# A change to a kernel

A Trainium2 kernel in raw Bass. Each change is traced through the code before it is run; then its result is given, and at the end why.

## The reference

~~~python
import numpy as np
import jax
import jax.numpy as jnp
def _softmax(x, axis=-1):
    return jax.nn.softmax(x, axis=axis)
def _gelu(x):
    return jax.nn.gelu(x, approximate=True)
def _silu(x):
    return jax.nn.silu(x)
def _sigmoid(x):
    return jax.nn.sigmoid(x)
def _layernorm(x, axis=-1, eps=1e-05):
    m = jnp.mean(x, axis=axis, keepdims=True)
    v = jnp.var(x, axis=axis, keepdims=True)
    return (x - m) / jnp.sqrt(v + eps)
def _scatter_add(tgt, idx, src, axis=0):
    return tgt.at[idx].add(src)
def _segment_sum(src, seg, n):
    return jax.ops.segment_sum(src, seg, n)
kernel_name = 'mk_rec_standalone_d1_rec_r8_252215'
def setup_inputs(seed: int=0):
    np.random.seed(seed)
    _w = jnp.asarray
    def _rec_inputs():
        import jax
        import jax.numpy as jnp
        _rk = jax.random.key(seed)
        r_x = -0.000123307 + 1.00004 * jax.random.normal(jax.random.fold_in(_rk, 1), (512, 40, 128), jnp.float32)
        return r_x
    r_x = _rec_inputs()
    def _L0_rec_setup():
        import jax, jax.numpy as jnp
        import numpy as np
        NUM_FEAT = 40
        EMBED_DIM = 128
        BATCH = 256
        _I, _J = np.triu_indices(NUM_FEAT, k=1)
        PAIR_I = jnp.asarray(_I, dtype=jnp.int32)
        PAIR_J = jnp.asarray(_J, dtype=jnp.int32)
        key = jax.random.key(seed)
        k1, k2 = jax.random.split(key)
        x = jax.random.normal(k1, (BATCH, NUM_FEAT, EMBED_DIM), dtype=jnp.float32)
        W = jax.random.normal(k2, (EMBED_DIM, EMBED_DIM), dtype=jnp.float32) * (1.0 / np.sqrt(EMBED_DIM))
        return {'x': x, 'W': W}
    _L0_rec_all = _L0_rec_setup()
    _L0_rec_in = {k: v for k, v in _L0_rec_all.items() if k in ('W',)}
    del _L0_rec_all
    return {'r_x': r_x, 'L0_rec_W': _L0_rec_in['W']}
def reference(r_x, L0_rec_W):
    import jax
    import jax.numpy as jnp
    def _L0_rec_ref(x, W):
        import jax, jax.numpy as jnp
        import numpy as np
        NUM_FEAT = 40
        EMBED_DIM = 128
        BATCH = 256
        _I, _J = np.triu_indices(NUM_FEAT, k=1)
        PAIR_I = jnp.asarray(_I, dtype=jnp.int32)
        PAIR_J = jnp.asarray(_J, dtype=jnp.int32)
        proj = jnp.einsum('bnd,ed->bne', x, W)
        out = proj[:, PAIR_I, :] * proj[:, PAIR_J, :]
        return out
    y = _L0_rec_ref(r_x, L0_rec_W)
    return y
_drawn_inputs = setup_inputs
def setup_inputs(seed=0):
    import zlib
    import numpy as np
    out = dict(_drawn_inputs(seed))
    spreads = {}
    factors = {}
    for name, (base, spread) in spreads.items():
        noise = np.random.default_rng([zlib.crc32(name.encode()), seed]).standard_normal(out[name].shape)
        drawn = base * np.exp(spread * noise) if base else spread * noise
        out[name] = jnp.asarray(drawn.astype(out[name].dtype))
    for name, factor in factors.items():
        out[name] = (out[name] * factor).astype(out[name].dtype)
    return out
~~~

## The kernel

This version passes the check below.

~~~python
import numpy as np
import concourse.bass as bass
from concourse import mybir
from contextlib import ExitStack
P = 128
FEATURES = 40
DIM = 128
PAIRS = FEATURES * (FEATURES - 1) // 2
FIRST_PAIR = [i * (FEATURES - 1) - i * (i - 1) // 2 for i in range(FEATURES)]
GROUP = 2
BANK_FEATURES = 2048 // (4 * DIM)
GROUPS = FEATURES // GROUP
FIRST_LOADS = [(36, 40), (28, 36), (0, 28)]
SLOTS = 3
CHUNK = 78
CHUNKS = PAIRS // CHUNK
assert CHUNKS * CHUNK == PAIRS
assert GROUPS * GROUP == FEATURES and GROUPS % 2 == 0 and GROUP <= BANK_FEATURES
def group_range(group):
    return FEATURES - (group + 1) * GROUP, FEATURES - group * GROUP
def group_of(i):
    return (FEATURES - 1 - i) // GROUP
def chunk_range(k):
    return PAIRS - (k + 1) * CHUNK, PAIRS - k * CHUNK
def chunk_rows(low, high):
    rows = []
    for i in reversed(range(FEATURES - 1)):
        a, b = max(low, FIRST_PAIR[i]), min(high, FIRST_PAIR[i + 1])
        if a < b:
            rows.append((i, i + 1 + a - FIRST_PAIR[i], b - a, a - low))
    return rows
def pairwise_products(nc, x, w, out):
    fp32 = mybir.dt.float32
    ALU = mybir.AluOpType
    tiles = x.shape[0] // P
    assert x.shape[0] == tiles * P and 2 <= tiles <= 4
    with ExitStack() as ctx:
        def sbuf(name, shape):
            return ctx.enter_context(nc.sbuf_tensor(name, shape, fp32))
        def psum(name, shape):
            return ctx.enter_context(nc.psum_tensor(name, shape, fp32))
        def sem(name):
            return ctx.enter_context(nc.semaphore(name))
        feats = sbuf("feats", [P, tiles, FEATURES, DIM])
        products = [sbuf(f"products{s}", [P, CHUNK, DIM]) for s in range(SLOTS)]
        x_turned = [sbuf(f"x_turned{k}", [DIM, GROUP, P]) for k in range(2)]
        w_in = sbuf("w_in", [DIM, DIM])
        w_turned = sbuf("w_turned", [DIM, DIM])
        identity = sbuf("identity", [P, P])
        turned_ps = [psum(f"turned_ps{k}", [DIM, BANK_FEATURES, P]) for k in range(2)]
        proj_ps = [psum(f"proj_ps{k}", [P, BANK_FEATURES, DIM]) for k in range(2)]
        w_ps = psum("w_ps", [DIM, DIM])
        w_loaded = sem("w_loaded")
        first_loaded = [sem(f"first_loaded{k}") for k in range(len(FIRST_LOADS))]
        tiles_loaded = sem("tiles_loaded")
        identity_zeroed = sem("identity_zeroed")
        identity_made = sem("identity_made")
        w_in_ps = sem("w_in_ps")
        w_ready = sem("w_ready")
        group_turned = sem("group_turned")
        x_turned_ready = sem("x_turned_ready")
        group_projected = sem("group_projected")
        proj_ready = sem("proj_ready")
        chunk_ready = sem("chunk_ready")
        stored = [sem(f"stored{s}") for s in range(SLOTS)]
        block = ctx.enter_context(nc.Block())
        @block.sync
        def _(sp):
            for k, (a, b) in enumerate(FIRST_LOADS):
                sp.dma_start(feats[:, 0, a:b, :], x[0:P, a:b, :]).then_inc(first_loaded[k], 16)
            for tile in range(1, tiles):
                sp.dma_start(feats[:, tile, :, :], x[tile * P:(tile + 1) * P, :, :]).then_inc(tiles_loaded, 16)
            for tile in range(tiles):
                for k in range(CHUNKS):
                    low, high = chunk_range(k)
                    c = tile * CHUNKS + k
                    sp.wait_ge(chunk_ready, c + 1)
                    sp.dma_start(out[tile * P:(tile + 1) * P, low:high, :],
                                 products[c % SLOTS][:, :, :]).then_inc(stored[c % SLOTS], 16)
            for slot in range(SLOTS):
                sp.wait_ge(stored[slot], 16 * len(range(slot, tiles * CHUNKS, SLOTS)))
        @block.gpsimd
        def _(pool):
            pool.memset(identity[:, :], 0.0).then_inc(identity_zeroed, 1)
            pool.wait_ge(identity_zeroed, 1)
            pool.affine_select(out=identity[:, :], in_=identity[:, :], compare_op=ALU.not_equal, fill=1.0,
                               base=0, pattern=[[-1, P]], channel_multiplier=1).then_inc(identity_made, 1)
        @block.tensor
        def _(pe):
            def turn(tile, group):
                a, b = group_range(group)
                for n in range(a, b):
                    last = pe.transpose(turned_ps[group % 2][:, n - a, :], feats[:, tile, n, :], identity[:, :])
                last.then_inc(group_turned, 1)
            def project(before, group):
                pe.wait_ge(x_turned_ready, before + (group + 1))
                if group >= 2:
                    pe.wait_ge(proj_ready, before + (group - 1))
                for k in range(GROUP):
                    last = pe.matmul(proj_ps[group % 2][:, k, :], x_turned[group % 2][:, k, :], w_turned[:, :],
                                     start=True, stop=True)
                last.then_inc(group_projected, 1)
            def last_banks_left(before):
                pe.wait_ge(proj_ready, before + GROUPS)
            pe.wait_ge(identity_made, 1)
            pe.wait_ge(w_loaded, 16)
            pe.transpose(w_ps[:, :], w_in[:, :], identity[:, :]).then_inc(w_in_ps, 1)
            starts = {group_of(b - 1): k for k, (a, b) in enumerate(FIRST_LOADS)}
            pe.wait_ge(first_loaded[0], 16)
            turn(0, 0)
            pe.wait_ge(w_ready, 1)
            for group in range(1, GROUPS):
                if group in starts:
                    pe.wait_ge(first_loaded[starts[group]], 16)
                turn(0, group)
                project(0, group - 1)
            project(0, GROUPS - 1)
            last_banks_left(0)
            pe.wait_ge(tiles_loaded, 16 * (tiles - 1))
            for tile in range(1, tiles):
                turn(tile, 0)
                for group in range(1, GROUPS):
                    turn(tile, group)
                    project(tile * GROUPS, group - 1)
                project(tile * GROUPS, GROUPS - 1)
                last_banks_left(tile * GROUPS)
        @block.scalar
        def _(act):
            act.dma_start(w_in[:, :], w).then_inc(w_loaded, 16)
            act.wait_ge(w_in_ps, 1)
            act.copy(w_turned[:, :], w_ps[:, :]).then_inc(w_ready, 1)
            def carry_turned(tile, group):
                act.wait_ge(group_turned, tile * GROUPS + group + 1)
                act.copy(x_turned[group % 2][:, :, :], turned_ps[group % 2][:, 0:GROUP, :]).then_inc(x_turned_ready, 1)
            def carry_projected(tile, group):
                a, b = group_range(group)
                act.wait_ge(group_projected, tile * GROUPS + group + 1)
                act.copy(feats[:, tile, a:b, :], proj_ps[group % 2][:, 0:GROUP, :]).then_inc(proj_ready, 1)
            for tile in range(tiles):
                carry_turned(tile, 0)
                for group in range(1, GROUPS):
                    carry_turned(tile, group)
                    carry_projected(tile, group - 1)
                carry_projected(tile, GROUPS - 1)
        @block.vector
        def _(dve):
            for tile in range(tiles):
                seen = 0
                for k in range(CHUNKS):
                    c = tile * CHUNKS + k
                    if c >= SLOTS:
                        dve.wait_ge(stored[c % SLOTS], 16 * (c // SLOTS))
                    for i, j, count, place in chunk_rows(*chunk_range(k)):
                        if group_of(i) >= seen:
                            seen = group_of(i) + 1
                            dve.wait_ge(proj_ready, tile * GROUPS + seen)
                        last = dve.tensor_tensor(
                            products[c % SLOTS][:, place:place + count, :],
                            feats[:, tile, i:i + 1, :].broadcast_to([P, count, DIM]),
                            feats[:, tile, j:j + count, :], ALU.mult)
                    last.then_inc(chunk_ready, 1)
_INS = ["r_x", "L0_rec_W"]
def kernel(**inputs):
    import concourse.bacc as _bacc
    from concourse.bass_utils import run_bass_kernel_spmd as _run
    nc = _bacc.Bacc("TRN2", target_bir_lowering=False, num_devices=1)
    arrays, args = {}, []
    for name in _INS:
        a = np.ascontiguousarray(inputs[name])
        arrays[f"in_{name}_dram"] = a
        args.append(nc.dram_tensor(f"in_{name}_dram", a.shape, mybir.dt.from_np(a.dtype), kind="ExternalInput").ap())
    shape = (inputs["r_x"].shape[0], PAIRS, DIM)
    args.append(nc.dram_tensor("out_dram", shape, mybir.dt.float32, kind="ExternalOutput").ap())
    pairwise_products(nc, *args)
    r = _run(nc, [arrays], core_ids=[0])
    return r.results[0]["out_dram"]
~~~

## The check

Each version is built for the chip and then run in the instruction-level simulator with its race detector on. The run must end, and the outputs must be finite and agree with the reference within bounds. A version can fail by a data race, a semaphore race, a deadlock, NaN or inf, wrong values, a read of memory that it has not written, or a refusal by the build. The simulator fills memory that was never written with NaN and refuses most reads of bytes that still belong to an earlier tile.

## Change 1, to the kernel above

~~~diff
--- before.py
+++ after.py
@@ -11,17 +11,34 @@
 BANK_FEATURES = 2048 // (4 * DIM)
 GROUPS = FEATURES // GROUP
 FIRST_LOADS = [(36, 40), (28, 36), (0, 28)]
+ROOM = 248
+ROWS = ROOM + 4 * FEATURES
 SLOTS = 3
-CHUNK = 78
-CHUNKS = PAIRS // CHUNK
-assert CHUNKS * CHUNK == PAIRS
+CHUNK = [78, 87, 98, 112]
+FIRST_ROW = [[14, 170, 92], [201, 114, 27], [230, 132, 34], [20, 256, 144]]
+CHUNKS = [-(-PAIRS // size) for size in CHUNK]
+def slots_overlap_only_old_chunks():
+    spans = [(FIRST_ROW[tile][k % SLOTS], FIRST_ROW[tile][k % SLOTS] + CHUNK[tile], tile)
+             for tile in range(len(CHUNK)) for k in range(CHUNKS[tile])]
+    for c, (a, b, tile) in enumerate(spans):
+        if a < 0 or b > ROOM + tile * FEATURES:
+            return False
+        if any(a < to and start < b for start, to, _ in spans[max(0, c - SLOTS + 1):c]):
+            return False
+    return True
+assert slots_overlap_only_old_chunks()
 assert GROUPS * GROUP == FEATURES and GROUPS % 2 == 0 and GROUP <= BANK_FEATURES
 def group_range(group):
     return FEATURES - (group + 1) * GROUP, FEATURES - group * GROUP
 def group_of(i):
     return (FEATURES - 1 - i) // GROUP
-def chunk_range(k):
-    return PAIRS - (k + 1) * CHUNK, PAIRS - k * CHUNK
+def chunk_range(tile, k):
+    return max(0, PAIRS - (k + 1) * CHUNK[tile]), PAIRS - k * CHUNK[tile]
+def chunk_number(tile, k):
+    return sum(CHUNKS[:tile]) + k
+def slot_rows(tile, k, place, count):
+    row = FIRST_ROW[tile][k % SLOTS] + place
+    return slice(row, row + count)
 def chunk_rows(low, high):
     rows = []
     for i in reversed(range(FEATURES - 1)):
@@ -33,7 +50,7 @@
     fp32 = mybir.dt.float32
     ALU = mybir.AluOpType
     tiles = x.shape[0] // P
-    assert x.shape[0] == tiles * P and 2 <= tiles <= 4
+    assert x.shape[0] == tiles * P and tiles == len(CHUNK)
     with ExitStack() as ctx:
         def sbuf(name, shape):
             return ctx.enter_context(nc.sbuf_tensor(name, shape, fp32))
@@ -41,8 +58,9 @@
             return ctx.enter_context(nc.psum_tensor(name, shape, fp32))
         def sem(name):
             return ctx.enter_context(nc.semaphore(name))
-        feats = sbuf("feats", [P, tiles, FEATURES, DIM])
-        products = [sbuf(f"products{s}", [P, CHUNK, DIM]) for s in range(SLOTS)]
+        rows = sbuf("rows", [P, ROWS, DIM])
+        def feats(tile, a, b):
+            return rows[:, ROOM + tile * FEATURES + a:ROOM + tile * FEATURES + b, :]
         x_turned = [sbuf(f"x_turned{k}", [DIM, GROUP, P]) for k in range(2)]
         w_in = sbuf("w_in", [DIM, DIM])
         w_turned = sbuf("w_turned", [DIM, DIM])
@@ -67,18 +85,19 @@
         @block.sync
         def _(sp):
             for k, (a, b) in enumerate(FIRST_LOADS):
-                sp.dma_start(feats[:, 0, a:b, :], x[0:P, a:b, :]).then_inc(first_loaded[k], 16)
+                sp.dma_start(feats(0, a, b), x[0:P, a:b, :]).then_inc(first_loaded[k], 16)
             for tile in range(1, tiles):
-                sp.dma_start(feats[:, tile, :, :], x[tile * P:(tile + 1) * P, :, :]).then_inc(tiles_loaded, 16)
+                sp.dma_start(feats(tile, 0, FEATURES),
+                             x[tile * P:(tile + 1) * P, :, :]).then_inc(tiles_loaded, 16)
             for tile in range(tiles):
-                for k in range(CHUNKS):
-                    low, high = chunk_range(k)
-                    c = tile * CHUNKS + k
+                for k in range(CHUNKS[tile]):
+                    low, high = chunk_range(tile, k)
+                    c = chunk_number(tile, k)
                     sp.wait_ge(chunk_ready, c + 1)
                     sp.dma_start(out[tile * P:(tile + 1) * P, low:high, :],
-                                 products[c % SLOTS][:, :, :]).then_inc(stored[c % SLOTS], 16)
+                                 rows[:, slot_rows(tile, k, 0, high - low), :]).then_inc(stored[c % SLOTS], 16)
             for slot in range(SLOTS):
-                sp.wait_ge(stored[slot], 16 * len(range(slot, tiles * CHUNKS, SLOTS)))
+                sp.wait_ge(stored[slot], 16 * len(range(slot, sum(CHUNKS), SLOTS)))
         @block.gpsimd
         def _(pool):
             pool.memset(identity[:, :], 0.0).then_inc(identity_zeroed, 1)
@@ -90,7 +109,7 @@
             def turn(tile, group):
                 a, b = group_range(group)
                 for n in range(a, b):
-                    last = pe.transpose(turned_ps[group % 2][:, n - a, :], feats[:, tile, n, :], identity[:, :])
+                    last = pe.transpose(turned_ps[group % 2][:, n - a, :], feats(tile, n, n + 1)[:, 0, :], identity[:, :])
                 last.then_inc(group_turned, 1)
             def project(before, group):
                 pe.wait_ge(x_turned_ready, before + (group + 1))
@@ -135,7 +154,7 @@
             def carry_projected(tile, group):
                 a, b = group_range(group)
                 act.wait_ge(group_projected, tile * GROUPS + group + 1)
-                act.copy(feats[:, tile, a:b, :], proj_ps[group % 2][:, 0:GROUP, :]).then_inc(proj_ready, 1)
+                act.copy(feats(tile, a, b), proj_ps[group % 2][:, 0:GROUP, :]).then_inc(proj_ready, 1)
             for tile in range(tiles):
                 carry_turned(tile, 0)
                 for group in range(1, GROUPS):
@@ -146,18 +165,20 @@
         def _(dve):
             for tile in range(tiles):
                 seen = 0
-                for k in range(CHUNKS):
-                    c = tile * CHUNKS + k
+                for k in range(CHUNKS[tile]):
+                    c = chunk_number(tile, k)
                     if c >= SLOTS:
                         dve.wait_ge(stored[c % SLOTS], 16 * (c // SLOTS))
-                    for i, j, count, place in chunk_rows(*chunk_range(k)):
+                    if k == 0 and tile > 0:
+                        dve.wait_ge(chunk_ready, c)
+                    for i, j, count, place in chunk_rows(*chunk_range(tile, k)):
                         if group_of(i) >= seen:
                             seen = group_of(i) + 1
                             dve.wait_ge(proj_ready, tile * GROUPS + seen)
                         last = dve.tensor_tensor(
-                            products[c % SLOTS][:, place:place + count, :],
-                            feats[:, tile, i:i + 1, :].broadcast_to([P, count, DIM]),
-                            feats[:, tile, j:j + count, :], ALU.mult)
+                            rows[:, slot_rows(tile, k, place, count), :],
+                            feats(tile, i, i + 1).broadcast_to([P, count, DIM]),
+                            feats(tile, j, j + count), ALU.mult)
                     last.then_inc(chunk_ready, 1)
 _INS = ["r_x", "L0_rec_W"]
 def kernel(**inputs):
~~~

### Trace

1. The hunks in order.
 - Constants: `ROOM = 248`, `ROWS = 408`; `CHUNK`, `FIRST_ROW` and `CHUNKS` are now per tile; a build-time assert is added.
 - `chunk_range(tile, k)` clips at 0. `chunk_number` and `slot_rows` are new.
 - The tile assert becomes `tiles == len(CHUNK)`.
 - `feats` and three `products` buffers become one `rows` [P, 408, 128], and `feats` becomes a function returning a slice.
 - SP: loads go to `feats(...)`, stores read `rows`, and final counts use `sum(CHUNKS)`.
 - PE: the transpose operand is `feats(tile, n, n + 1)[:, 0, :]`.
 - ACT: the copy destination is `feats(tile, a, b)`.
 - DVE: new chunk numbers, a new wait on `chunk_ready` at a tile's first chunk, and operands in `rows`.

2. Counts. `PAIRS` is 780. `CHUNKS` is 10, 9, 8, 7: 780/78 = 10, 87·9 = 783, 98·8 = 784, 112·7 = 784. The sum is 34. Chunks 0-9 belong to tile 0, 10-18 to tile 1, 19-26 to tile 2, 27-33 to tile 3. With 512 samples `tiles` is 4, so the assert holds.

3. Space, since little is left. `rows`: 408·512 = 208896 bytes per partition. `x_turned`: 2·2·512 = 2048. `w_in`, `w_turned`, `identity`: 3·512 = 1536. The total is 212480. The Trainium skill's SBUF page gives 224 KiB active less 16 KiB for DMA descriptor scratch, about 208 KiB, which is 212992. So 512 bytes remain. The old total was 81920 + 119808 + 3584 = 205312. It fits by the printed numbers, unless the builder holds more than 512 bytes of its own, which the code does not show.

4. Layout. `feats` of tiles 0 to 3 sit at rows 248-288, 288-328, 328-368, 368-408. Slots by `k % 3`:
 - tile 0: [14,92), [170,248), [92,170); ceiling 248.
 - tile 1: [201,288), [114,201), [27,114); ceiling 288.
 - tile 2: [230,328), [132,230), [34,132); ceiling 328.
 - tile 3: [20,132), [256,368), [144,256); ceiling 368.
 Every end is within `ROOM + tile * FEATURES`, so no chunk of a tile touches its own features or a later tile's. Thus the early loads of tiles 1-3 and ACT's writes ahead of DVE meet no product of the current or earlier tiles.

5. Does the assert hold at tile borders? It compares each span with the two before it. Chunk 10 [201,288) against 9 [14,92) and 8 [92,170): clear. Chunk 11 [114,201) against 10 and 9: clear. Chunk 19 [230,328) against 18 [27,114) and 17 [114,201): clear. Chunk 20 [132,230) against 19 and 18: clear. Chunk 27 [20,132) against 26 [132,230) and 25 [230,328): clear. Chunk 28 [256,368) against 27 and 26: clear. Chunk 29 [144,256) against 28 and 27: clear. Inside a tile the three slots do not overlap. The build goes past the assert.

6. Rows go by `k % SLOTS`, semaphores by `c % SLOTS`. In tile 1, c = k + 10, so they differ. Can a chunk overwrite rows still being stored? The line is `dve.wait_ge(stored[c % SLOTS], 16 * (c // SLOTS))`. For c = 19: `stored[1] >= 96`, stores 1, 4, 7, 10, 13, 16; chunk 16 (k = 6) is the last in [201,288). For c = 20: `stored[2] >= 96`, ending at 17, last in [114,201). For c = 21: `stored[0] >= 112`, seven stores ending at 18, last in [27,114). In general chunk c waits for c-3, and c-1 and c-2 earlier waited for c-4 and c-5, so every chunk up to c-3 is stored. Step 5 covers c-1 and c-2. The mismatch is harmless.

7. Can increments from two stores mix on one `stored` semaphore? The skill's DMA page warns that two DMAs in flight on one semaphore can fill a count early. Store c needs `chunk_ready >= c + 1`, and DVE writes chunk c only after `stored` shows c-3 complete. One store per semaphore is in flight. The final waits are `range(slot, 34, 3)`: 12, 11, 11 stores, matching chunks 0-33.

8. Old features overwritten: chunk 10 writes [248,288), features of tile 0. Who else uses them?
 - DVE's own reads: `if k == 0 and tile > 0: dve.wait_ge(chunk_ready, c)` with c = 10 waits for all ten increments. Each sits on the last multiply of a chunk, and the PSUM page calls VectorE's queue strict FIFO. The reads are finished.
 - ACT writes and PE reads: tile 0's last row is i = 0, group 19, so DVE has passed `proj_ready >= 20`. That follows `group_projected`, then `x_turned_ready`, then `group_turned`, which the transposes raise; PE had waited on the loads.
 Chunk 19 takes rows up to 328 after `chunk_ready >= 19`; chunk 28 takes [328,368) after the wait at chunk 27. Both follow the same chain, with `proj_ready` at 40 and 60.

9. Could the new wait hang? Only DVE increments `chunk_ready`, and chunks 0 to c-1 precede chunk c on its queue, so value c is reached without chunk c. The `stored` wait before it needs only c-3's store, which SP issues on `chunk_ready >= c - 2`. No cycle. SP also reads the semaphore, but nothing clears it.

10. Ragged last chunks. Tile 1, k = 8: low max(0, -3) = 0, high 84. `chunk_rows(0, 84)` places 84 rows from 0; the store takes `slot_rows(1, 8, 0, 84)` and `out[..., 0:84, :]`, equal shapes. Tile 2, k = 7: high 780 - 686 = 94. Tile 3, k = 6: high 780 - 672 = 108. Every stored row is written by a multiply of its own chunk, and all 780 pairs are covered once.

11. Are the multiply's operands separate and legal? The output ends at or below row `ROOM + tile * FEATURES`, where the inputs begin, so none overlap. All start at partition 0, so the skill's two-quadrant hang does not apply. The PE operand reduces to [P, DIM], as before. The local `rows` list in `chunk_rows` is another scope. A 112-row store is 57344 contiguous bytes per partition, a single run, far from the descriptor count limit.

12. PSUM code, `first_loaded`, `tiles_loaded` and `last_banks_left` keep their lines and 20 groups per tile, independent of chunk size. DVE's `proj_ready` wait still precedes the first row of a new group, and j > i lies in the same or an earlier group.

13. Weighing: no step leaves a fault. The riskiest access is chunk 10's write over tile 0's features, closed by `dve.wait_ge(chunk_ready, c)` with the earlier `proj_ready >= 20`. The remaining doubt is the 512 bytes of SBUF headroom. The forecast is that the version passes.

Verdict before the run: it passes the check (chance of passing: 90 in 100).

### Result

The version passed the check.

## Why change 1 passed

A near version was refused by the build:

~~~text
AssertionError: ran out of SBUF while allocating tensor identity (dt.float32[128, 128]); need 512B, have 352B (base=228992, top=229344)
  line 193, in kernel: pairwise_products(nc, *args)
  line 67, in pairwise_products: identity = sbuf("identity", [P, P])
  line 56, in sbuf: return ctx.enter_context(nc.sbuf_tensor(name, shape, fp32))
~~~

From that version to this one:

~~~diff
--- before.py
+++ after.py
@@ -12,9 +12,9 @@
 GROUPS = FEATURES // GROUP
 FIRST_LOADS = [(36, 40), (28, 36), (0, 28)]
-ROOM = 249
+ROOM = 248
 ROWS = ROOM + 4 * FEATURES
 SLOTS = 3
 CHUNK = [78, 87, 98, 112]
-FIRST_ROW = [[15, 171, 93], [202, 115, 28], [231, 133, 35], [21, 257, 145]]
+FIRST_ROW = [[14, 170, 92], [201, 114, 27], [230, 132, 34], [20, 256, 144]]
 CHUNKS = [-(-PAIRS // size) for size in CHUNK]
 def slots_overlap_only_old_chunks():
@@ -170,4 +170,6 @@
                     if c >= SLOTS:
                         dve.wait_ge(stored[c % SLOTS], 16 * (c // SLOTS))
+                    if k == 0 and tile > 0:
+                        dve.wait_ge(chunk_ready, c)
                     for i, j, count, place in chunk_rows(*chunk_range(tile, k)):
                         if group_of(i) >= seen:
~~~

It most easily breaks on SBUF space. `ROOM = 248` gives `ROWS` 408, so `rows` takes 408·512 = 208896 bytes per partition. With `x_turned` (2048), `w_in`, `w_turned` and `identity` (1536), the total is 212480.

The near version had `ROOM = 249`: 409 rows, 209408 bytes, 212992 in all. Its message says that `identity`, the last SBUF tensor, needed 512 bytes and had 352. The tensors before it take 209408 + 2048 + 1024 = 212480, so the space starts at 228992 − 212480 = 16512 and offers 229344 − 16512 = 212832. One row less frees 512 bytes: all tensors fit, likely with 352 to spare. The rule that decides is the builder's allocation limit, from the message. It is 160 bytes below the roughly 208 KiB (212992) of the Trainium skill's SBUF page.

The other exposed place is reuse of old features: chunk 10 covers rows 201 to 288, over tile 0's features at 248 to 288. Here `dve.wait_ge(chunk_ready, c)` orders that write after tile 0's multiplies have completed. The near version lacks this line, but its build stopped at the allocation, so what the missing wait would have done there is not run.

On a chip. No chip run of this version is shown, and a pass in the simulator leaves that open.

The trace in hindsight. Steps 3, 8 and 6 carry the pass: space, reuse of old features, and stores against slot reuse.

Step 3: "So 512 bytes remain" is false by the message: 212832 − 212480 = 352. Step 13 repeats it in "the 512 bytes of SBUF headroom". Step 3 left open what the builder holds for itself, a guess about unprinted behaviour; the result settles that doubt, since the kernel fits.

Step 12 says that the PSUM code, `first_loaded` and `tiles_loaded` "keep their lines"; the diff edits the load lines that raise both semaphores, the transpose into `turned_ps` and the copy out of `proj_ps`, though only in their `feats` operands, so the waits and counts stand.

Recounted and correct: 34 chunks, the waits 96, 96 and 112 at chunks 19, 20 and 21, the final store counts 12, 11 and 11, and the clipped ends 84, 94 and 108.

To carry over. When a change enlarges one buffer until SBUF is nearly full, add up every tensor in bytes and leave margin below 208 KiB, because this builder offered 160 bytes less. When output rows overlay old inputs, find the wait that puts the write after the last read.
